# Expert-weight loads in `experts` moved from the SP queue to the GpSimd queue, with the load semaphores rearranged

A Trainium2 kernel in raw Bass, reviewed for correctness before it was run.

## The reference

~~~python
import numpy as np
import jax
import jax.numpy as jnp
def _softmax(x, axis=-1):
    return jax.nn.softmax(x, axis=axis)
def _gelu(x):
    return jax.nn.gelu(x, approximate=True)
def _silu(x):
    return jax.nn.silu(x)
def _sigmoid(x):
    return jax.nn.sigmoid(x)
def _layernorm(x, axis=-1, eps=1e-05):
    m = jnp.mean(x, axis=axis, keepdims=True)
    v = jnp.var(x, axis=axis, keepdims=True)
    return (x - m) / jnp.sqrt(v + eps)
def _scatter_add(tgt, idx, src, axis=0):
    return tgt.at[idx].add(src)
def _segment_sum(src, seg, n):
    return jax.ops.segment_sum(src, seg, n)
kernel_name = 'mk_perceiver_d1_seqx_r4_843d24'
def setup_inputs(seed: int=0):
    np.random.seed(seed)
    _w = jnp.asarray
    def _rec_inputs():
        import jax
        import jax.numpy as jnp
        _rk = jax.random.key(seed)
        x = -0.0002928 + 1 * jax.random.normal(jax.random.fold_in(_rk, 1), (32, 64, 256), jnp.float32)
        _lenS = 64 - jax.random.randint(jax.random.fold_in(_rk, 7), (32,), 0, max(1, 64 // 4) + 1, jnp.int32)
        _lenS2 = 1601 - jax.random.randint(jax.random.fold_in(_rk, 8), (32,), 0, max(1, 1601 // 4) + 1, jnp.int32)
        _ctx_768P = jax.random.normal(jax.random.fold_in(_rk, 11), (32, 16, 192), jnp.float32)
        _ctx_768c = jax.random.dirichlet(jax.random.fold_in(_rk, 511), 0.3 * jnp.ones((16,), jnp.float32), (32, 1601))
        _ctx_768t = jnp.einsum('bsk,bkd->bsd', _ctx_768c, _ctx_768P)
        _ctx_768t = _ctx_768t * jax.lax.rsqrt(jnp.mean(jnp.square(_ctx_768t)) + 1e-12) * 0.953939
        ctx_768 = 2.09791e-05 + 1.00001 * (_ctx_768t + 0.3 * jax.random.normal(jax.random.fold_in(_rk, 611), (32, 1601, 192), jnp.float32))
        return (x, ctx_768)
    x, ctx_768 = _rec_inputs()
    def _L0_xattn_setup():
        import jax, jax.numpy as jnp
        import numpy as np
        B, LQ, LKV = (2, 512, 512)
        C, CTX, H, DK = (256, 192, 16, 64)
        SCALE = DK ** (-0.5)
        key = jax.random.key(seed)
        kx, ky, kq, kkv, kp, kb = jax.random.split(key, 6)
        return {'x': jax.random.normal(kx, (B, LQ, C), dtype=jnp.float32), 'y': jax.random.normal(ky, (B, LKV, CTX), dtype=jnp.float32), 'Wq': jax.random.normal(kq, (C, H * DK), dtype=jnp.float32) * C ** (-0.5), 'Wkv': jax.random.normal(kkv, (CTX, 2 * H * DK), dtype=jnp.float32) * CTX ** (-0.5), 'Wproj': jax.random.normal(kp, (H * DK, C), dtype=jnp.float32) * (H * DK) ** (-0.5), 'bproj': jax.random.normal(kb, (C,), dtype=jnp.float32) * 0.01}
    _L0_xattn_all = _L0_xattn_setup()
    _L0_xattn_in = {k: v for k, v in _L0_xattn_all.items() if k in ('Wq', 'Wkv', 'Wproj', 'bproj')}
    del _L0_xattn_all
    def _L0_attn_setup():
        import jax, jax.numpy as jnp
        import numpy as np
        D_MODEL = 256
        D_STATE = 16
        D_CONV = 4
        EXPAND = 2
        D_INNER = EXPAND * D_MODEL
        DT_MIN, DT_MAX = (0.001, 0.1)
        BATCH, SEQ = (4, 512)
        def _silu(v):
            return v * jax.nn.sigmoid(v)
        key = jax.random.key(seed)
        ks = jax.random.split(key, 5)
        x = jax.random.normal(ks[0], (BATCH, SEQ, D_MODEL), jnp.float32)
        W_in = jax.random.normal(ks[1], (2 * D_INNER, D_MODEL), jnp.float32) / np.sqrt(D_MODEL)
        conv_w = jax.random.normal(ks[2], (D_INNER, D_CONV), jnp.float32) / np.sqrt(D_CONV)
        conv_b = jnp.zeros((D_INNER,), jnp.float32)
        W_xproj = jax.random.normal(ks[3], (2 * D_STATE + 1, D_INNER), jnp.float32) / np.sqrt(D_INNER)
        A_log = jnp.log(jnp.arange(1, D_STATE + 1, dtype=jnp.float32))
        D_param = jnp.ones((D_INNER,), jnp.float32)
        W_out = jax.random.normal(ks[4], (D_MODEL, D_INNER), jnp.float32) / np.sqrt(D_INNER)
        return dict(x=x, W_in=W_in, conv_w=conv_w, conv_b=conv_b, W_xproj=W_xproj, A_log=A_log, D_param=D_param, W_out=W_out)
    _L0_attn_all = _L0_attn_setup()
    _L0_attn_in = {k: v for k, v in _L0_attn_all.items() if k in ('W_in', 'conv_w', 'conv_b', 'W_xproj', 'A_log', 'D_param', 'W_out')}
    del _L0_attn_all
    def _L0_ffn_setup():
        import jax, jax.numpy as jnp
        import numpy as np
        H = 256
        DFF = 1024
        E = 8
        B = 8
        S = 128
        INIT_LAMBDA = 0.2
        key = jax.random.key(seed)
        ks = jax.random.split(key, 9)
        hidden_states = jax.random.normal(ks[0], (S, B, H), dtype=jnp.float32)
        gW1 = 0.01 * jax.random.normal(ks[1], (H, H), dtype=jnp.float32)
        gb1 = jnp.zeros((H,), dtype=jnp.float32)
        gW2 = 0.01 * jax.random.normal(ks[2], (E, H), dtype=jnp.float32)
        gb2 = jnp.full((E,), INIT_LAMBDA, dtype=jnp.float32)
        sc1 = 1.0 / np.sqrt(H)
        sc2 = 1.0 / np.sqrt(DFF)
        eW1 = sc1 * jax.random.normal(ks[3], (E, DFF, H), dtype=jnp.float32)
        eb1 = sc1 * jax.random.normal(ks[4], (E, DFF), dtype=jnp.float32)
        eW2 = sc2 * jax.random.normal(ks[5], (E, H, DFF), dtype=jnp.float32)
        eb2 = sc2 * jax.random.normal(ks[6], (E, H), dtype=jnp.float32)
        return {'hidden_states': hidden_states, 'gW1': gW1, 'gb1': gb1, 'gW2': gW2, 'gb2': gb2, 'eW1': eW1, 'eb1': eb1, 'eW2': eW2, 'eb2': eb2}
    _L0_ffn_all = _L0_ffn_setup()
    _L0_ffn_in = {k: v for k, v in _L0_ffn_all.items() if k in ('gW1', 'gb1', 'gW2', 'gb2', 'eW1', 'eb1', 'eW2', 'eb2')}
    del _L0_ffn_all
    return {'x': x, 'ctx_768': ctx_768, 'L0_xattn_Wq': _L0_xattn_in['Wq'], 'L0_xattn_Wkv': _L0_xattn_in['Wkv'], 'L0_xattn_Wproj': _L0_xattn_in['Wproj'], 'L0_xattn_bproj': _L0_xattn_in['bproj'], 'L0_attn_W_in': _L0_attn_in['W_in'], 'L0_attn_conv_w': _L0_attn_in['conv_w'], 'L0_attn_conv_b': _L0_attn_in['conv_b'], 'L0_attn_W_xproj': _L0_attn_in['W_xproj'], 'L0_attn_A_log': _L0_attn_in['A_log'], 'L0_attn_D_param': _L0_attn_in['D_param'], 'L0_attn_W_out': _L0_attn_in['W_out'], 'L0_ffn_gW1': _L0_ffn_in['gW1'], 'L0_ffn_gb1': _L0_ffn_in['gb1'], 'L0_ffn_gW2': _L0_ffn_in['gW2'], 'L0_ffn_gb2': _L0_ffn_in['gb2'], 'L0_ffn_eW1': _L0_ffn_in['eW1'], 'L0_ffn_eb1': _L0_ffn_in['eb1'], 'L0_ffn_eW2': _L0_ffn_in['eW2'], 'L0_ffn_eb2': _L0_ffn_in['eb2']}
def reference(x, ctx_768, L0_xattn_Wq, L0_xattn_Wkv, L0_xattn_Wproj, L0_xattn_bproj, L0_attn_W_in, L0_attn_conv_w, L0_attn_conv_b, L0_attn_W_xproj, L0_attn_A_log, L0_attn_D_param, L0_attn_W_out, L0_ffn_gW1, L0_ffn_gb1, L0_ffn_gW2, L0_ffn_gb2, L0_ffn_eW1, L0_ffn_eb1, L0_ffn_eW2, L0_ffn_eb2):
    import jax
    import jax.numpy as jnp
    def _L0_xattn_ref(x, y, Wq, Wkv, Wproj, bproj):
        import jax, jax.numpy as jnp
        import numpy as np
        B, LQ, LKV = (2, 512, 512)
        C, CTX, H, DK = (256, 192, 16, 64)
        SCALE = DK ** (-0.5)
        b, lq, _ = x.shape
        lkv = y.shape[1]
        q = (x @ Wq).reshape(b, lq, H, DK).transpose(0, 2, 1, 3)
        kv = (y @ Wkv).reshape(b, lkv, 2, H, DK).transpose(2, 0, 3, 1, 4)
        k, v = (kv[0], kv[1])
        atten = jax.nn.softmax(jnp.einsum('bhid,bhjd->bhij', q, k) * SCALE, axis=-1)
        res = jnp.einsum('bhij,bhjd->bhid', atten, v)
        res = res.transpose(0, 2, 1, 3).reshape(b, lq, H * DK)
        out = res @ Wproj + bproj
        return out
    def _L0_attn_ref(x, W_in, conv_w, conv_b, W_xproj, A_log, D_param, W_out):
        import jax, jax.numpy as jnp
        import numpy as np
        D_MODEL = 256
        D_STATE = 16
        D_CONV = 4
        EXPAND = 2
        D_INNER = EXPAND * D_MODEL
        DT_MIN, DT_MAX = (0.001, 0.1)
        BATCH, SEQ = (4, 512)
        def _silu(v):
            return v * jax.nn.sigmoid(v)
        b, l, d = x.shape
        xz = x @ W_in.T
        x_proj, z = jnp.split(xz, 2, axis=-1)
        xp = jnp.pad(x_proj, ((0, 0), (D_CONV - 1, 0), (0, 0)))
        x_conv = conv_b + sum((xp[:, k:k + l, :] * conv_w[:, k] for k in range(D_CONV)))
        x_conv = _silu(x_conv)
        x_dbl = x_conv @ W_xproj.T
        Bmat = x_dbl[..., :D_STATE]
        Cmat = x_dbl[..., D_STATE:2 * D_STATE]
        dt = jnp.clip(jax.nn.softplus(x_dbl[..., -1]), DT_MIN, DT_MAX)
        A = -jnp.exp(A_log)
        def step(h, inp):
            x_t, dt_t, B_t, C_t = inp
            dt_A = jnp.clip(dt_t[:, None] * A, -20.0, 0.0)
            A_bar = jnp.exp(dt_A)[:, None, :]
            B_bar = jnp.clip(dt_t[:, None] * B_t, -10.0, 10.0)[:, None, :]
            h = jnp.clip(A_bar * h + B_bar * x_t[:, :, None], -100.0, 100.0)
            y_t = jnp.einsum('bds,bs->bd', h, C_t)
            return (h, y_t)
        h0 = jnp.zeros((b, D_INNER, D_STATE), x.dtype)
        xs = (jnp.swapaxes(x_conv, 0, 1), jnp.swapaxes(dt, 0, 1), jnp.swapaxes(Bmat, 0, 1), jnp.swapaxes(Cmat, 0, 1))
        _, ys = jax.lax.scan(step, h0, xs)
        y = jnp.swapaxes(ys, 0, 1)
        y = y * _silu(z) + x_conv * D_param
        return y @ W_out.T
    def _L0_ffn_ref(hidden_states, gW1, gb1, gW2, gb2, eW1, eb1, eW2, eb2):
        import jax, jax.numpy as jnp
        import numpy as np
        H = 256
        DFF = 1024
        E = 8
        B = 8
        S = 128
        INIT_LAMBDA = 0.2
        x = jnp.transpose(hidden_states, (1, 0, 2))
        h = jax.nn.relu(jnp.einsum('bsh,oh->bso', x, gW1) + gb1)
        gate = jnp.einsum('bsh,eh->bse', h, gW2) + gb2
        g = gate.mean(axis=1)
        W1 = jnp.einsum('be,eoi->boi', g, eW1)
        b1 = g @ eb1
        W2 = jnp.einsum('be,eoi->boi', g, eW2)
        b2 = g @ eb2
        y = jax.nn.relu(jnp.einsum('bsi,boi->bso', x, W1) + b1[:, None, :])
        y = jnp.einsum('bsi,boi->bso', y, W2) + b2[:, None, :]
        return jnp.transpose(y, (1, 0, 2))
    x = x + _L0_xattn_ref(_layernorm(x, axis=-1), ctx_768, L0_xattn_Wq, L0_xattn_Wkv, L0_xattn_Wproj, L0_xattn_bproj)
    x = x + _L0_attn_ref(_layernorm(x, axis=-1), L0_attn_W_in, L0_attn_conv_w, L0_attn_conv_b, L0_attn_W_xproj, L0_attn_A_log, L0_attn_D_param, L0_attn_W_out)
    x = x + _L0_ffn_ref(_layernorm(x, axis=-1), L0_ffn_gW1, L0_ffn_gb1, L0_ffn_gW2, L0_ffn_gb2, L0_ffn_eW1, L0_ffn_eb1, L0_ffn_eW2, L0_ffn_eb2)
    return x
_drawn_inputs = setup_inputs
def setup_inputs(seed=0):
    import zlib
    import numpy as np
    out = dict(_drawn_inputs(seed))
    spreads = {'L0_attn_conv_b': (0.0, 0.1),
     'L0_attn_D_param': (1.0, 0.2),
     'L0_ffn_gb1': (0.0, 0.8),
     'L0_ffn_gb2': (0.20000000298023224, 0.2)}
    factors = {'L0_xattn_bproj': 5.882,
     'L0_ffn_gW1': 8.0,
     'L0_ffn_gW2': 3.131,
     'L0_ffn_eb1': 5.7,
     'L0_ffn_eb2': 4.317}
    for name, (base, spread) in spreads.items():
        noise = np.random.default_rng([zlib.crc32(name.encode()), seed]).standard_normal(out[name].shape)
        drawn = base * np.exp(spread * noise) if base else spread * noise
        out[name] = jnp.asarray(drawn.astype(out[name].dtype))
    for name, factor in factors.items():
        out[name] = (out[name] * factor).astype(out[name].dtype)
    return out
~~~

## The kernel before

This version passed the check below.

Parts that the change does not touch are left out, as marked.

~~~python
from contextlib import ExitStack
import numpy as np
import concourse.bass as bass
from concourse import mybir
F32 = mybir.dt.float32
F16 = mybir.dt.float16
ALU = mybir.AluOpType
ACT = mybir.ActivationFunctionType
AX_X = mybir.AxisListType.X
P = 128
B, T, C = 32, 64, 256
J, CTX = 1601, 192
H, DK = 16, 64
HP = H // 2
PAIR_TOK = 2 * T
NPAIR = B // 2
JT = J // P
JR = J - JT * P
JN = JT + 1
JD = P - JR
C1 = CTX - P
SCALE = DK ** -0.5
EPS = 1e-5
DI, DS, DC = 512, 16, 4
KD = DI // P
XD = 2 * DS + 1
E, DFF = 8, 1024
FT = DFF // P
NST = 4 * FT
def bank(psum, i, n=512):
    return psum[:, 512 * i:512 * i + n]
class LayerNorm:
    def __init__(self, nc, ctx, tag, X, ident, psum, xT, nhalf, xn=None, room=None):
        def sb(name, shape):
            return ctx.enter_context(nc.sbuf_tensor(f"{tag}_{name}", shape, F32))
        def sem(name):
            return ctx.enter_context(nc.semaphore(f"{tag}_{name}"))
# ... lines 38 to 113 left out
class GateRoom:
    def __init__(self, Q0, sem):
# ... lines 116 to 127 left out
        half = Q0[:, :, :, :].rearrange("p s b n -> p (s b n)")
        self.wnat_in, self.hi_cut, self.lo_cut = sem("wnat_first"), sem("ff_hi_cut"), sem("ff_lo_cut")
        self.rows_in = [sem(f"ff_rows_in{n}") for n in range(3)]
        self.cols = half[:, 4096:6144]
        self.wrow = [half[:, 6144 + 512 * h:6656 + 512 * h] for h in range(4)]
def halves_by_column(pool, nat, cols, st, room):
# ... lines 134 to 139 left out
    for h in range(4):
        ins = pool.tensor_tensor(v[:, h, 1], nat[:, h], v[:, h, 0], ALU.subtract)
    ins.then_inc(room.lo_cut, 1)
def turn_halves(sp, cols, rows, st, h, room):
    if h == 0:
        sp.wait_ge(room.lo_cut, st + 1)
    sp.dma_start_transpose(rows[h].rearrange("p (u n) -> p u n", u=4), cols[:, 512 * h:512 * h + 512])\
      .then_inc(room.rows_in[st % 3], 16)
# ... lines 148 to 176 left out
def build(nc, a, out):
    with ExitStack() as top:
        def sem(name):
            return top.enter_context(nc.semaphore(name))
        def tensor_in(ctx):
            def sb(name, shape, dt=F32):
                return ctx.enter_context(nc.sbuf_tensor(name, shape, dt))
            return sb
        sb = tensor_in(top)
        psum = top.enter_context(nc.psum_tensor("psum", [P, 8 * 512], F32))
        X = sb("X", [P, NPAIR, C])
# ... lines 188 to 190 left out
        XS = nc.dram_tensor("x_rows", (B * T, C), F32, kind="Internal").ap()
# ... lines 192 to 198 left out
def attention(nc, a, sem, tensor_in, psum, X, ident, nhalf, xT, Q0, ss):
    with ExitStack() as ctx:
# ... lines 201 to 207 left out
        Q = [Q0, sb("Q1", [P, 4, 2, H * T], F16)]
        yN = [sb(f"yN{i}", [P, JN, 2 * CTX], F16) for i in range(2)]
        yT = [sb(f"yT{i}", [P, 3, J + 1], F16) for i in range(2)]
        JH = 801
        PIECES, RING = 8, 3
# ... lines 213 to 222 left out
        OT = sb("OT", [P, HP, 2, 3, P], F16)
        R = [sb(f"R{i}", [P, 2, 4, PAIR_TOK], F16) for i in range(2)]
# ... lines 225 to 245 left out
        SB = 223
        psS = psum[:, SB:SB + J]
        CHUNKS = [(max(0, 512 * c - SB), min(J, 512 * (c + 1) - SB)) for c in range(4)]
# ... lines 249 to 253 left out
        CUTS = HP // 2
# ... lines 255 to 291 left out
        NT = 16 * NPAIR
        BEHIND = 2
# ... lines 294 to 910 left out
def state_space(nc, a, sem, tensor_in, psum, X, ident, nhalf, xT, XS, ss, room):
# ... lines 912 to 914 left out
    GB = P // DS
    NG = B // GB
    GT = GB * T
    TB = T // 8
    WIN = (2 * GB - 1) * DS
    XR = P
    with ExitStack() as ctx:
# ... lines 922 to 925 left out
        ABC = sb("ABC", [P, 3, NG, T])
# ... lines 927 to 937 left out
        with ExitStack() as cs:
# ... lines 939 to 967 left out
            PARTS = (slice(0, NG - 1), slice(NG - 1, NG))
# ... lines 969 to 1224 left out
        NHF = T // 4
        Wout = sb("Wout", [P, KD, C])
        m8 = sb("m8", [P, GB])
        LR = 4 * GB + 1
        LC = [sb(f"LC{n}", [P, NG, 4 * LR]) for n in range(2)]
# ... lines 1230 to 1237 left out
        LAG = 18
# ... lines 1239 to 1255 left out
        EARLY = (T - LAG) // KD
        THROUGH = (0, 1, 3, 5)
# ... lines 1258 to 1263 left out
        def _(sp):
# ... lines 1265 to 1267 left out
            with nc.allow_non_contiguous_dma(reason="small parameters"):
                sp.dma_start(room.gW2, a["gW2T"].rearrange("(k p) n -> p k n", p=P)).then_inc(gate_in, 16)
                sp.dma_start(room.gb1, a["gb1"].rearrange("(k p) -> p k", p=P)).then_inc(gate_in, 16)
                for q in range(8):
                    sp.dma_start(room.gb2[16 * q:16 * q + 16, :],
                                 a["gb2"].rearrange("(e o) -> e o", o=1)[:, None, :].to_broadcast([E, 2, 1])).then_inc(gate_in, 16)
            sp.dma_start(wnat0, a["WF"][0:E, :, 0:P].rearrange("e p n -> p e n")).then_inc(room.wnat_in, 16)
            sp.wait_ge(gate_in, 16 * 11)
            sp.wait_ge(ln.turned, 6)
# ... lines 1277 to 1299 left out
                if t % 4 == 3 and f:
                    gate(f - 1)
                if t >= LAG and (t - LAG) % KD == KD - 1:
                    add((t - LAG) // KD)
            def stats(pairs):
                dve.wait_ge(x2_added, pairs.stop)
                ln.pair_stats(dve, pairs)
            stats(range(0, 5))
            gate(NHF - 1)
            stats(range(5, EARLY))
            ln.pair_factors(dve, slice(0, EARLY), EARLY)
            add(EARLY)
            add(EARLY + 1)
            ln.pair_rows(dve, range(0, EARLY), 1)
            for p in range(EARLY + 2, NPAIR):
                add(p)
            stats(range(EARLY, NPAIR))
            ln.pair_factors(dve, slice(EARLY, NPAIR), NPAIR + 6)
            def sum_hidden(n):
                c, m = divmod(n, 2)
                dve.wait_ge(gate_relu, n + 1)
                dve.tensor_reduce(room.sums[:, m, 16 * c:16 * c + 16], Hr[n % 4].rearrange("p (t b) -> p t b", b=B), AX_X,
                                  ALU.add).then_inc(gate_sum, 1)
            ln.pair_rows(dve, range(EARLY, NPAIR), 2)
            for n in range(8):
                sum_hidden(n)
        @block.scalar
        def _(act):
            def copy_sums(f):
                act.wait_ge(y_done, 4 * f + 4)
                if f >= 2:
                    act.wait_ge(y_turned, f - 1)
                act.activation(ysb[f % 2][:, :], psY[f % 2], ACT.Copy).then_inc(ysb_kept, 1)
            for t in range(1, T):
                for g in range(NG):
                    act.wait_ge(clipped, NG * (t - 1) + g + 1)
                    act.activation(h1[g][:, :], hs[g][(t + 1) % 2][:, :], ACT.Copy,
                                   scale=dec[:, g, t:t + 1]).then_inc(h1_done, 1)
                    if t % 4 == 1 and g == 1 and t >= 4:
                        copy_sums(t // 4 - 1)
            copy_sums(NHF - 1)
            def relu(n):
                act.wait_ge(gate_h, n + 1)
                if n == 0:
                    act.wait_ge(h2_done, NG * T)
                if n >= 4:
                    act.wait_ge(gate_sum, n - 3)
                act.activation(Hr[n % 4], bank(psum, n % 2), ACT.Relu, bias=room.gb1[:, n % 2:n % 2 + 1])\
                   .then_inc(gate_relu, 1)
            for g in range(4):
                ln.keep(act, g)
            act.wait_ge(gate_in, 16 * 11)
            relu(0)
            relu(1)
            ln.keep(act, 4)
            relu(2)
            relu(3)
            for g in range(5, 8):
                ln.keep(act, g)
            for n in range(4, 8):
                relu(n)
        @block.gpsimd
        def _(pool):
            def own_c(f):
                if f >= 2:
                    pool.wait_ge(y_done, 4 * (f - 1))
                else:
                    pool.memset(LC[f][:, :, :], 0.0).then_inc(cleared, 1)
                    pool.wait_ge(m8_in, 16)
                    pool.wait_ge(cleared, f + 1)
                lc = LC[f % 2][:, :, :].rearrange("p g (t r) -> p g t r", r=LR)[:, :, :, 0:4 * GB]
                lc = lc.rearrange("p g t (b s) -> p g t b s", s=4)[:, :, :, :, 0]
                pool.tensor_tensor(lc, ABC[:, 1, :, 4 * f:4 * f + 4][:, :, :, None].to_broadcast([P, NG, 4, GB]),
                                   m8[:, :][:, None, None, :].to_broadcast([P, NG, 4, GB]), ALU.mult).then_inc(lc_done, 1)
            def through(i, g):
                z, x = (v[:, :, g * GT:(g + 1) * GT].rearrange("p k (b t) -> p k b t", b=GB)[:, :, :, i * 8:i * 8 + 8]
                        for v in (zs, xD))
                o = zt[:, :, i * 8 * B:(i + 1) * 8 * B].rearrange("p k (t b) -> p k b t", b=B)[:, :, g * GB:(g + 1) * GB, :]
                pool.wait_ge(gated, 2 * i + 2)
                pool.tensor_tensor(o, z, x, ALU.add).then_inc(y_ready, 1)
            for t in range(T):
                for g in range(NG):
                    pool.wait_ge(h2_done, NG * t + g + 1)
                    if t >= 2:
                        pool.wait_ge(y_done, t - 1)
                    pool.tensor_scalar(hs[g][t % 2][:, :], h2[g][:, :], 100.0, -100.0, ALU.min,
                                       ALU.max).then_inc(clipped, 1)
                f = t // 4
                if t < 2:
                    own_c(t)
                if t % 4 == 2 and 0 < f < NHF - 1:
                    own_c(f + 1)
                if t >= 12 and (t - 12) % 8 in THROUGH:
                    through((t - 12) // 8, THROUGH.index((t - 12) % 8))
            through(TB - 2, 3)
            for g in range(NG):
                through(TB - 1, g)
            ln.pair_power(pool, slice(0, EARLY), 1)
            ln.pair_power(pool, slice(EARLY, NPAIR), 2)
            pool.wait_ge(room.wnat_in, 16)
            pool.wait_ge(ln.turned, 4)
            halves_by_column(pool, wnat0, room.cols, 0, room)
        @block.tensor
        def _(pe):
            def spread_x(t):
                for g in range(NG):
                    if t:
                        pe.wait_ge(h2_done, NG * (t - 1) + g + 1)
                    pe.matmul(psU[g], sel[:, t % 8, :], Xtm[:, t // 8 + g * TB, :],
                              start=True, stop=True).then_inc(u_done, 1)
            def turn_sums(f):
                pe.wait_ge(ysb_kept, f + 1)
                if f:
                    pe.wait_ge(gated, f)
                for k in range(KD):
                    ins = pe.transpose(psT[:, k * P:(k + 1) * P], ysb[f % 2][:, k * P:(k + 1) * P], ident[:, :])
                ins.then_inc(y_turned, 1)
            def sums(t):
                f, s = divmod(t, 4)
                if s == 0:
                    pe.wait_ge(lc_done, f + 1)
                    if f >= 2:
                        pe.wait_ge(ysb_kept, f - 1)
                pe.wait_ge(clipped, NG * (t + 1))
                for g in range(NG):
                    ins = pe.matmul(psY[f % 2][32 * g:32 * g + 32, :], LC[f % 2][:, g, 32 * s:32 * s + 32],
                                    hs[g][t % 2][:, :], start=(s == 0), stop=(s == 3))
                ins.then_inc(y_done, 1)
            def output(n):
                p, k = divmod(n, KD)
                if k == 0:
                    if p == 0:
                        pe.wait_ge(wout_in, 16)
                    pe.wait_ge(y_ready, 4 * (p // 2) + 4)
                    if 0 < p < NPAIR - NG:
                        pe.wait_ge(x2_added, p)
                ins = pe.matmul(psW(p), zt[:, k, p * PAIR_TOK:(p + 1) * PAIR_TOK], Wout[:, k, :],
                                start=(k == 0), stop=(k == KD - 1))
                if k == KD - 1:
                    ins.then_inc(out_done, 1)
            pe.wait_ge(sel_in, 16 * 2 * GB)
            spread_x(0)
            for t in range(T):
                if t + 1 < T:
                    spread_x(t + 1)
                if t % 4 == 2 and t >= 4:
                    turn_sums(t // 4 - 1)
                if t >= LAG:
                    output(t - LAG)
                sums(t)
            turn_sums(NHF - 1)
            for n in range(T - LAG, NPAIR * KD):
                output(n)
            pe.wait_ge(gated, NHF)
            pe.wait_ge(x2_added, NPAIR - NG)
            def hidden(c):
                pe.wait_ge(ln.kept, 2 * c + 2)
                if c == 0:
                    pe.wait_ge(gate_in, 16 * 11)
                    pe.wait_ge(x2_added, NPAIR)
                for m in range(2):
                    n = 2 * c + m
                    if n >= 2:
                        pe.wait_ge(gate_relu, n - 1)
                    for k in range(2):
                        ins = pe.matmul(bank(psum, n % 2), room.gW1[:, k, m * P:(m + 1) * P], xT[:, k, c * 512:(c + 1) * 512],
                                        start=(k == 0), stop=(k == 1))
                    ins.then_inc(gate_h, 1)
            for g in range(4):
                ln.turn(pe, g)
            hidden(0)
            ln.turn(pe, 4)
            hidden(1)
            for g in range(5, 8):
                ln.turn(pe, g)
            hidden(2)
            hidden(3)
def experts(nc, a, out, sem, tensor_in, psum, X, ident, nhalf, xT, room):
    NQ = T // 4
    with ExitStack() as ctx:
        sb = tensor_in(ctx)
        W1 = [sb(f"W1_{k}", [P, T, P]) for k in range(2)]
        W2 = sb("W2", [P, T, C])
        wnat = [sb(f"wnat{n}", [P, E, P]) for n in range(2)]
        cols = [room.cols, sb("wcol", [P, 16 * P], F16)[:, :]]
        wrow1, wrow2 = sb("wrow1", [P, 16 * P], F16), sb("wrow2", [P, 8 * P], F16)
        rows = [room.wrow, [wrow1[:, 512 * h:512 * h + 512] for h in range(4)],
                [xT[:, k, B * T:].bitcast(F16) for k in range(2)] + [wrow2[:, 512 * h:512 * h + 512] for h in range(2)]]
        tiles = [[v.rearrange("p (v n) -> p v n", v=4) for v in parts] for parts in rows]
        hT = room.hT
        Gbd = [sb(f"Gbd{n}", [P, T, 2], F16) for n in range(2)]
        Gexp = sb("Gexp", [P, T, B], F16)
        eb1s = sb("eb1s", [P, DFF], F16)
        eb2s = sb("eb2s", [P, C], F16)
        own = sb("own", [P, 2])
        by_row = W1[1][:, 0, 0:32]
        first = sb("first", [P, 1])
        ghi = sb("ghi", [P, T], F16)
        glo = W1[1][:, 1, 0:T // 2].bitcast(F16)
        wnat_in = [sem(f"wnat_in{n}") for n in range(2)]
        w_small = sem("ff_w_small")
        eb_done, eb_clear = sem("eb_done"), sem("eb_clear")
        g_mm = sem("g_mm")
        g_step = sem("g_step")
        g_rows = sem("g_rows")
        mixed = [sem(f"mixed{i}") for i in range(2)]
        kept_even = sem("kept_even")
        kept_odd = sem("kept_odd")
        def load_natural(sp, st):
            ob, q = divmod(st, 4)
            if q < 2:
                src = a["WF"][0:E, :, q * DFF + ob * P:q * DFF + ob * P + P].rearrange("e p n -> p e n")
            else:
                src = a["WF"][E + ob].rearrange("p (e n) -> p e n", e=E)[:, :, (q - 2) * P:(q - 1) * P]
            sp.dma_start(wnat[st % 2][:, :, :], src).then_inc(wnat_in[st % 2], 16)
        def split(pool, st):
            pool.wait_ge(wnat_in[st % 2], 16 * ((st + 1) // 2))
            if st >= 2:
                pool.wait_ge(room.rows_in[(st - 2) % 3], 64 * ((st - 2) // 3) + 64)
            halves_by_column(pool, wnat[st % 2][:, :, :], cols[st % 2], st, room)
        hpre_all = sb("hpre", [P, 2, 512])
        hpre = [hpre_all[:, n, :] for n in range(2)]
        eb1r, eb2r = hpre_all[:, :, :].rearrange("p n c -> p (n c)"), room.eb2r
        gW2, gb2, hs = room.gW2, room.gb2, room.sums
        g32 = W1[0][:, 0, 0:T]
        gW2w = W2[:, 2:4, 0:P]
        wide = sem("wide")
        h_done = sem("h_done")
        hpre_kept = sem("hpre_kept")
        h_turned = sem("h_turned")
        h_kept = sem("h_kept")
        u_done = sem("u_done")
        added = sem("added")
        stored = sem("stored")
        QUADS = [range(2 * k, 2 * k + 2) for k in range(8)]
        block = ctx.enter_context(nc.Block())
        def mix_psum(n):
            return psum[:, 1024 * (n % 2):1024 * (n % 2) + 1024]
        def apply_bank(n):
            return bank(psum, 4 + n % 4)
        def mixed_out(st, u):
            s, cols = st % 4, slice(16 * u, 16 * u + 16)
            if s < 2:
                return W1[s][:, :, cols].rearrange("p t (g a) -> p t g a", a=2)
            return W2[:, :, (s - 2) * P + 16 * u:(s - 2) * P + 16 * u + 16].rearrange("p t (g a) -> p t g a", a=2)
        def mixed_in(n):
            return mix_psum(n).rearrange("p (g t a) -> p t g a", g=8, a=2)
        @block.sync
        def _(sp):
            for st in (1, 2):
                load_natural(sp, st)
            sp.wait_ge(eb_clear, 2)
            for q in range(3):
                sp.dma_start(eb1r[32 * q:32 * q + 16, :], a["eb1"][:, None, :].to_broadcast([E, 2, DFF])).then_inc(w_small, 16)
                sp.dma_start(eb2r[32 * q:32 * q + 16, :], a["eb2"][:, None, :].to_broadcast([E, 2, C])).then_inc(w_small, 16)
            for st in range(1, NST):
                if st >= 3:
                    for m in mixed:
                        sp.wait_ge(m, 4 * (st - 2))
                for i in range(4):
                    turn_halves(sp, cols[st % 2], rows[st % 3], st, i, room)
                if st + 2 < NST:
                    load_natural(sp, st + 2)
            to = out.rearrange("(b q j) c -> j b q c", q=NQ, j=4)
            for q in range(0, NQ, 4):
                sp.wait_ge(added, 8 * (FT - 1) + q // 2 + 2)
                for j in range(4):
                    sp.dma_start(to[j][:, q:q + 4, :], X[32 * j:32 * j + 32, q:q + 4, :]).then_inc(stored, 16)
            sp.wait_ge(stored, 16 * NQ)
        @block.gpsimd
        def _(pool):
            for m in range(2):
                pool.tensor_copy(gW2w[:, m, :].rearrange("p (q e a) -> p q e a", q=8, e=E),
                                 gW2[:, m, :][:, None, :, None].to_broadcast([P, 8, E, 2])).then_inc(wide, 1)
            for st in range(1, NST):
                split(pool, st)
        @block.tensor
        def _(pe):
            def mix(st, v):
                n = 4 * st + v
                if n == 0:
                    pe.wait_ge(g_step, 7)
                    pe.wait_ge(eb_done, 1)
                if v == 0:
                    pe.wait_ge(room.rows_in[st % 3], 64 * (st // 3) + 64)
                def step(i, pair):
                    h, g = divmod(i, 2)
                    for q in (2 * pair, 2 * pair + 1):
                        r = slice(32 * q, 32 * q + 32)
                        ins = pe.matmul(bank(psum, q)[:, P * h:P * h + P], tiles[st % 3][h][r, v, :],
                                        Gbd[g][r, :, :].rearrange("p t a -> p (t a)"), start=(g == 0), stop=(g == 1))
                    if i == 7:
                        ins.then_inc(mixed[pair], 1)
                early = 2 * (n % 2)
                if n:
                    pe.wait_ge(kept_even, n)
                for i in range(early):
                    step(i, 0)
                if n:
                    pe.wait_ge(kept_odd, n)
                for i in range(8):
                    if i + early < 8:
                        step(i + early, 0)
                    step(i, 1)
            def apply1(ob, q):
                G, r = divmod(q, 4)
                if ob == q == 0:
                    pe.wait_ge(g_rows, 3)
                    pe.wait_ge(eb_done, 5)
                if q == 0:
                    pe.wait_ge(kept_even, 16 * ob + 8)
                    pe.wait_ge(kept_odd, 16 * ob + 8)
                if r == 0 and ob:
                    pe.wait_ge(added, 8 * (ob - 1) + 4 + G + 1)
                ps = apply_bank(G)[:, r * P:(r + 1) * P]
                pe.matmul(ps, Gexp[0:96, 4 * q:4 * q + 4, :].rearrange("p t b -> p (t b)"), eb1s[0:96, ob * P:(ob + 1) * P],
                          start=True, stop=False)
                for k in range(2):
                    for j in range(4):
                        t = 4 * q + j
                        ins = pe.matmul(ps[32 * j:32 * j + 32, :], xT[:, k, t * B:(t + 1) * B], W1[k][:, t, :],
                                        start=False, stop=(k == 1))
                if r == 3:
                    ins.then_inc(h_done, 1)
            def turn(ob, G):
                pe.wait_ge(hpre_kept, 4 * ob + G + 1)
                for r in range(4):
                    ins = pe.transpose(apply_bank(G)[:, r * P:(r + 1) * P], hpre[G % 2][:, r * P:(r + 1) * P], ident[:, :])
                ins.then_inc(h_turned, 1)
            def apply2(ob, q):
                Q, r = divmod(q, 2)
                if q == 0:
                    pe.wait_ge(kept_even, 16 * ob + 16)
                    pe.wait_ge(kept_odd, 16 * ob + 16)
                if q % 4 == 0:
                    pe.wait_ge(h_kept, 4 * ob + q // 4 + 1)
                if r == 0:
                    if Q < 4:
                        pe.wait_ge(h_kept, 4 * ob + Q + 1)
                    else:
                        pe.wait_ge(added, 8 * ob + Q - 4 + 1)
                ps = apply_bank(4 + Q)[:, r * C:(r + 1) * C]
                if ob == 0:
                    pe.matmul(ps, Gexp[0:96, 4 * q:4 * q + 4, :].rearrange("p t b -> p (t b)"), eb2s[0:96, :],
                              start=True, stop=False)
                for j in range(4):
                    t = 4 * q + j
                    ins = pe.matmul(ps[32 * j:32 * j + 32, :], hT[:, t * B:(t + 1) * B], W2[:, t, :],
                                    start=(ob > 0), stop=True)
                if r == 1:
                    ins.then_inc(u_done, 1)
            def keep_clock(n):
                for _ in range(2 * n):
                    pe.matmul(apply_bank(2)[:, 0:2 * P], ident[:, :].bitcast(F16)[:, 0:P], ident[:, :].bitcast(F16), start=True, stop=True)
            pe.wait_ge(wide, 2)
            for m in range(2):
                ins = pe.matmul(psum[:, 1024:1024 + T], gW2w[:, m, :], hs[:, m, :], start=(m == 0), stop=(m == 1))
            ins.then_inc(g_mm, 1)
            for half in range(2 * FT + 1):
                ob, second = divmod(half, 2)
                for k in range(8):
                    if half < 2 * FT:
                        st, v = 2 * half + k // 4, k % 4
                        mix(st, v)
                    if half == 0:
                        keep_clock(3 if k % 2 == 0 else 5)
                    if second:
                        for q in QUADS[k]:
                            apply1(ob, q)
                        if k in (2, 4, 6):
                            turn(ob, k // 2 - 1)
                    elif ob:
                        if k == 0:
                            turn(ob - 1, 3)
                        for q in QUADS[k]:
                            apply2(ob - 1, q)
        @block.scalar
        def _(act):
            def keep_mixed(st, v):
                pair = v % 2
                act.wait_ge(mixed[pair], 4 * st + v + 1)
                act.activation(mixed_out(st, 2 * v + pair), mixed_in(pair), ACT.Copy)\
                   .then_inc(kept_odd if pair else kept_even, 1)
            def keep_pre(ob, G):
                act.wait_ge(h_done, 4 * ob + G + 1)
                if 4 * ob + G >= 2:
                    act.wait_ge(h_turned, 4 * ob + G - 1)
                act.activation(hpre[G % 2], apply_bank(G), ACT.Copy).then_inc(hpre_kept, 1)
            def keep_turned(ob, G):
                act.wait_ge(h_turned, 4 * ob + G + 1)
                act.activation(hT[:, 512 * G:512 * G + 512], apply_bank(G), ACT.Relu).then_inc(h_kept, 1)
            for half in range(2 * FT + 1):
                ob, second = divmod(half, 2)
                for k in range(8):
                    if half < 2 * FT:
                        st, v = 2 * half + k // 4, k % 4
                        keep_mixed(st, v)
                    if second:
                        if k in (2, 4, 6):
                            keep_turned(ob, k // 2 - 1)
                        if k % 2:
                            keep_pre(ob, k // 2)
                    elif ob and k == 0:
                        keep_turned(ob - 1, 3)
        @block.vector
        def _(dve):
            def keep_mixed(st, v):
                pair = 1 - v % 2
                dve.wait_ge(mixed[pair], 4 * st + v + 1)
                dve.tensor_copy(mixed_out(st, 2 * v + pair), mixed_in(pair)).then_inc(kept_odd if pair else kept_even, 1)
            def add(ob, Q):
                dve.wait_ge(u_done, 8 * ob + Q + 1)
                if ob:
                    dve.wait_ge(added, 8 * (ob - 1) + Q + 1)
                x = X[:, 2 * Q:2 * Q + 2, :].rearrange("p q c -> p (q c)")
                dve.tensor_tensor(x, apply_bank(4 + Q), x, ALU.add).then_inc(added, 1)
            def bias_rows(n):
                if n == 0:
                    dve.wait_ge(w_small, 16 * 6)
                s, r = ((eb1s, eb1r), (eb2s, eb2r))[n % 2]
                if n < 2:
                    dve.tensor_copy(s[0:96, :], r[0:96, :]).then_inc(eb_done, 1)
                else:
                    dve.wait_ge(eb_done, n)
                    dve.tensor_tensor(s[64:96, :], r[64:96, :], s[64:96, :], ALU.subtract).then_inc(eb_done, 1)
            def gate_rows(q):
                rows = slice(32 * q, 32 * q + 32)
                dve.tensor_scalar(Gexp[rows, :, :], (ghi, glo, ghi)[q][rows, :][:, :, None].to_broadcast([32, T, B]),
                                  first[rows, 0:1], None, ALU.mult).then_inc(g_rows, 1)
            dve.memset(eb1r[0:96, :], 0.0).then_inc(eb_clear, 1)
            dve.memset(eb2r[0:96, :], 0.0).then_inc(eb_clear, 1)
            dve.tensor_reduce(own[:, :], ident[:, :].rearrange("p (g a) -> p a g", a=2), AX_X, ALU.add).then_inc(g_step, 1)
            dve.tensor_reduce(by_row, ident[:, :].rearrange("p (q r) -> p r q", r=32), AX_X, ALU.add).then_inc(g_step, 1)
            dve.wait_ge(g_mm, 1)
            dve.tensor_scalar(g32, psum[:, 1024:1024 + T], 1.0 / B, gb2[:, 0:1], ALU.mult, ALU.add).then_inc(g_step, 1)
            dve.wait_ge(g_step, 3)
            dve.tensor_copy(ghi[:, :], g32).then_inc(g_step, 1)
            dve.wait_ge(g_step, 4)
            dve.tensor_tensor(glo, g32, ghi[:, :], ALU.subtract).then_inc(g_step, 1)
            dve.wait_ge(g_step, 5)
            for g, part in enumerate((ghi, glo)):
                dve.tensor_tensor(Gbd[g][:, :, :], part[:, :][:, :, None].to_broadcast([P, T, 2]),
                                  own[:, :][:, None, :].to_broadcast([P, T, 2]), ALU.mult).then_inc(g_step, 1)
            dve.tensor_reduce(first[:, :], by_row[:, 0:16].rearrange("p (e a) -> p a e", a=2)[:, 0:1, :], AX_X,
                              ALU.add).then_inc(eb_done, 1)
            dve.wait_ge(eb_done, 1)
            for half in range(2 * FT + 1):
                ob, second = divmod(half, 2)
                for k in range(8):
                    if half < 2 * FT:
                        st, v = 2 * half + k // 4, k % 4
                        keep_mixed(st, v)
                    if half == 0 and k < 3:
                        gate_rows(k)
                    if half == 0 and 3 <= k < 7:
                        bias_rows(k - 3)
                    if ob and not second:
                        for Q in range(QUADS[k].start // 2, QUADS[k].stop // 2):
                            add(ob - 1, Q)
def kernel(**inputs):
    import concourse.bacc as bacc
    from concourse.bass_utils import run_bass_kernel_spmd
    given = {k.removeprefix("L0_"): np.asarray(v) for k, v in inputs.items()}
    Wkv, ctx = given["xattn_Wkv"], given["ctx_768"]
    HD = H * DK
    wk, wv = (w.T.reshape(HP, 2, DK, CTX) for w in (Wkv[:, :HD], Wkv[:, HD:]))
    WkS = np.zeros((2, DK, HP, 2, 2 * P), np.float32)
    WvS = np.zeros((2, DK, HP, 3, P), np.float32)
    for h2 in range(2):
        k, v = wk[:, h2].transpose(1, 0, 2), wv[:, h2].transpose(1, 0, 2)
        WkS[h2, :, :, h2, :CTX] = k
        WkS[h2, :, :, h2, CTX:] = k[:, :, P:]
        WvS[h2, :, :, h2] = v[:, :, :P]
        WvS[h2, :, :, 2, h2 * C1:(h2 + 1) * C1] = v[:, :, P:]
    WxT, side = given["attn_W_xproj"].T, P - DS
    Wx = np.concatenate([WxT[:, :2 * DS], np.repeat(WxT[:, 2 * DS:], P - 2 * DS, axis=1)], axis=1)
    spread = np.zeros((P, 3, P + side), np.float32)
# ... lines 1777 to 1783 left out
    arrays = {
# ... lines 1785 to 1792 left out
        "Wx": Wx, "spread": spread, "A_log8": np.tile(given["attn_A_log"], P // DS).reshape(P, 1), "Dp": given["attn_D_param"],
# ... lines 1794 to 1802 left out
    a = {k.removeprefix("in_"): nc.dram_tensor(k, v.shape, mybir.dt.from_np(v.dtype), kind="ExternalInput").ap() for k, v in arrays.items()}
    out = nc.dram_tensor("out_0", (B * T, C), F32, kind="ExternalOutput").ap()
# ... lines 1805 to 1808 left out
~~~

## The change

The natural-layout weight tiles `wnat` for steps 3 to 31 are now fetched by GpSimd, right after it has finished splitting the tile that used the same slot. The fetch then no longer sits on SP behind the wait for `mixed` and the four transposing DMAs of the step. SP still fetches steps 1 and 2 at the start of the block, and these count on a new semaphore, `wnat_12`. The pair `wnat_in` is left to the GpSimd loads alone, with the wait values in `split` shifted to match.

~~~diff
--- before.py
+++ after.py
@@ -1496,25 +1496,29 @@
         first = sb("first", [P, 1])
         ghi = sb("ghi", [P, T], F16)
         glo = W1[1][:, 1, 0:T // 2].bitcast(F16)
         wnat_in = [sem(f"wnat_in{n}") for n in range(2)]
+        wnat_12 = sem("wnat_12")
         w_small = sem("ff_w_small")
         eb_done, eb_clear = sem("eb_done"), sem("eb_clear")
         g_mm = sem("g_mm")
         g_step = sem("g_step")
         g_rows = sem("g_rows")
         mixed = [sem(f"mixed{i}") for i in range(2)]
         kept_even = sem("kept_even")
         kept_odd = sem("kept_odd")
-        def load_natural(sp, st):
+        def load_natural(sp, st, landed):
             ob, q = divmod(st, 4)
             if q < 2:
                 src = a["WF"][0:E, :, q * DFF + ob * P:q * DFF + ob * P + P].rearrange("e p n -> p e n")
             else:
                 src = a["WF"][E + ob].rearrange("p (e n) -> p e n", e=E)[:, :, (q - 2) * P:(q - 1) * P]
-            sp.dma_start(wnat[st % 2][:, :, :], src).then_inc(wnat_in[st % 2], 16)
+            sp.dma_start(wnat[st % 2][:, :, :], src).then_inc(landed, 16)
         def split(pool, st):
-            pool.wait_ge(wnat_in[st % 2], 16 * ((st + 1) // 2))
+            if st < 3:
+                pool.wait_ge(wnat_12, 16 * st)
+            else:
+                pool.wait_ge(wnat_in[st % 2], 16 * ((st - 1) // 2))
             if st >= 2:
                 pool.wait_ge(room.rows_in[(st - 2) % 3], 64 * ((st - 2) // 3) + 64)
             halves_by_column(pool, wnat[st % 2][:, :, :], cols[st % 2], st, room)
         hpre_all = sb("hpre", [P, 2, 512])
@@ -1546,9 +1550,9 @@
             return mix_psum(n).rearrange("p (g t a) -> p t g a", g=8, a=2)
         @block.sync
         def _(sp):
             for st in (1, 2):
-                load_natural(sp, st)
+                load_natural(sp, st, wnat_12)
             sp.wait_ge(eb_clear, 2)
             for q in range(3):
                 sp.dma_start(eb1r[32 * q:32 * q + 16, :], a["eb1"][:, None, :].to_broadcast([E, 2, DFF])).then_inc(w_small, 16)
                 sp.dma_start(eb2r[32 * q:32 * q + 16, :], a["eb2"][:, None, :].to_broadcast([E, 2, C])).then_inc(w_small, 16)
@@ -1557,10 +1561,8 @@
                     for m in mixed:
                         sp.wait_ge(m, 4 * (st - 2))
                 for i in range(4):
                     turn_halves(sp, cols[st % 2], rows[st % 3], st, i, room)
-                if st + 2 < NST:
-                    load_natural(sp, st + 2)
             to = out.rearrange("(b q j) c -> j b q c", q=NQ, j=4)
             for q in range(0, NQ, 4):
                 sp.wait_ge(added, 8 * (FT - 1) + q // 2 + 2)
                 for j in range(4):
@@ -1572,8 +1574,11 @@
                 pool.tensor_copy(gW2w[:, m, :].rearrange("p (q e a) -> p q e a", q=8, e=E),
                                  gW2[:, m, :][:, None, :, None].to_broadcast([P, 8, E, 2])).then_inc(wide, 1)
             for st in range(1, NST):
                 split(pool, st)
+                if st + 2 < NST:
+                    pool.wait_ge(room.lo_cut, st + 1)
+                    load_natural(pool, st + 2, wnat_in[st % 2])
         @block.tensor
         def _(pe):
             def mix(st, v):
                 n = 4 * st + v
~~~

## The check

The check is the build for the chip, then a run in the instruction-level simulator with its race detector on. The run must end, and the outputs must be finite and agree with the reference within bounds. The ways it can end:

A. it passes
B. a data race: two accesses to the same memory (SBUF, PSUM or DRAM) that nothing orders, a PSUM bank conflict among them
C. a semaphore race: a wait that different increments can meet, or an increment or clear that is not ordered with a wait and can change what the wait sees
D. deadlock or hang: instructions wait on each other for ever, whether the build finds the cycle, the simulator stops, or the run times out
E. NaN or inf turns up in an output or on the way
F. wrong values: finite, but they differ from the reference by more than the check allows
G. a read of memory that was never written or still holds another tile's data, or an access out of bounds
H. the build refuses the kernel: no space, an operand or instruction that the hardware rules do not allow, or a check of the builder such as low-precision accumulation
I. the chip stops the program with an error

## The review, before the run

**First loads, steps 1 and 2 (least trusted).** SP runs `for st in (1, 2): load_natural(sp, st, wnat_12)`. Step 1 fills `wnat[1]` and step 2 fills `wnat[0]`. Both add 16 to `wnat_12`, and SP waits on nothing between them. The next wait, `sp.wait_ge(eb_clear, 2)`, comes after both and concerns other buffers. Both loads are therefore in flight together.

On the reader's side, `split(pool, 1)` does `pool.wait_ge(wnat_12, 16 * st)`, which is a wait for 16 out of a possible 32. Each transfer has 128 partitions as its slowest dimension on both sides, so it is spread over 16 DMA engines that each post +1. Eight engines done with both loads already give 16, with half of `wnat[1]` not landed. If load 2 finishes first, 16 is also reached.

The Trainium skill, "DMA: Bandwidth & Descriptors", says completion is not FIFO per issuing engine. It asks for one semaphore per in-flight slot, because a later DMA's increments can fill an earlier one's count. So the wait for 16 does not identify load 1. `halves_by_column` could then read `wnat[1]` while load 1 is still writing it.

The old code kept the loads apart: step 1 on `wnat_in[1]` and step 2 on `wnat_in[0]`, each waited to 16. `split(pool, 2)` waits for 32, the full total, and is sound. No other line orders load 1 before the first split. `room.rows_in` is waited on only from step 2, and there for step 0.

**Other shared DMA semaphores.** `w_small` is waited at 16·6, `gate_in` at 16·11, and `rows_in` at multiples of 64 that cover all four transposes of a step. Each of these waits for a whole group. The wait on `wnat_12` at 16 is the only one in the shown code that stops partway through a group in flight.

**GpSimd loads, counts.** After `split(st)`, load st+2 increments `wnat_in[st % 2]`, which has the same parity as st+2.
- Step 3 waits 16·1 on `wnat_in[1]`, step 4 waits 16·1 on `wnat_in[0]`, and step 5 waits 32.
- The last odd step, 31, waits 240; loads 3, 5, …, 31 are 15 loads, or 240.
- The last even step, 30, waits 224; loads 4, …, 30 are 14 loads, or 224.
- Load st+2 is issued only after `split(st)` has waited for load st, so each `wnat_in` has at most one load in flight.

**Reuse of `wnat`.** `pool.wait_ge(room.lo_cut, st + 1)` precedes the load. `lo_cut` is 1 from step 0, in the earlier block, plus one per split, so the value means that the subtract of step st is complete. This is the same guard that SP used through `turn_halves`. Keeping the wait although both sides are on GpSimd is right, since a DMA is not held back by unfinished compute.

**`cols` and `rows`.** Their guards are unchanged: `rows_in` for step st-2 before rewriting `cols`, and `mixed` at 4·(st-2) before rewriting `rows`.

**Deadlock.** GpSimd waits for its own `hi_cut` and `lo_cut`, for SP's loads of steps 1 and 2 and its own later loads, and for the turns of step st-2. SP waits for `lo_cut` of step st and for mixing through step st-3. Every dependency goes to the same or an earlier step, and load st+2 needs only split st. No cycle.

**Build and layout.** The DMA keeps its F32 source and tile and its contiguous 128-element runs, so it needs no cast and is legal on the GpSimd queue. At 1024 runs of 512 bytes, each engine gets about 64 descriptors per side. No buffer grows; one semaphore is added. The SP transposes beside plain GpSimd loads form only one transposing stream.

**Numerics, uninitialised reads, PSUM.** Values and access patterns are unchanged, and PSUM is not touched.

A detector that checks which increments can satisfy a wait should stop at `wnat_12` ≥ 16. If it reports the consequence instead, it would be a race on `wnat[1]`.

A 9%, B 6%, C 79%, D 2%, E 0.5%, F 0.5%, G 1%, H 1.5%, I 0.5%.

Forecast: C

## The result

The version failed with a semaphore race.

~~~text
SemaphoreRace: Pool (I-35943) waits for semaphore $236 wnat_12 >= 16, which can be met by SP (I-35695) (incremented it to 16) and also by SP (I-35696) (incremented it to 32): on hardware the wait may pass after either.
~~~

## The repair

A later version passed the same check. Against the failing version:

~~~diff
--- before.py
+++ after.py
@@ -1491,37 +1491,37 @@
         Gexp = sb("Gexp", [P, T, B], F16)
         eb1s = sb("eb1s", [P, DFF], F16)
         eb2s = sb("eb2s", [P, C], F16)
         own = sb("own", [P, 2])
         by_row = W1[1][:, 0, 0:32]
         first = sb("first", [P, 1])
         ghi = sb("ghi", [P, T], F16)
         glo = W1[1][:, 1, 0:T // 2].bitcast(F16)
         wnat_in = [sem(f"wnat_in{n}") for n in range(2)]
-        wnat_12 = sem("wnat_12")
+        wnat_12 = [sem(f"wnat_first{n}") for n in (1, 2)]
         w_small = sem("ff_w_small")
         eb_done, eb_clear = sem("eb_done"), sem("eb_clear")
         g_mm = sem("g_mm")
         g_step = sem("g_step")
         g_rows = sem("g_rows")
         mixed = [sem(f"mixed{i}") for i in range(2)]
         kept_even = sem("kept_even")
         kept_odd = sem("kept_odd")
         def load_natural(sp, st, landed):
             ob, q = divmod(st, 4)
             if q < 2:
                 src = a["WF"][0:E, :, q * DFF + ob * P:q * DFF + ob * P + P].rearrange("e p n -> p e n")
             else:
                 src = a["WF"][E + ob].rearrange("p (e n) -> p e n", e=E)[:, :, (q - 2) * P:(q - 1) * P]
             sp.dma_start(wnat[st % 2][:, :, :], src).then_inc(landed, 16)
         def split(pool, st):
             if st < 3:
-                pool.wait_ge(wnat_12, 16 * st)
+                pool.wait_ge(wnat_12[st - 1], 16)
             else:
                 pool.wait_ge(wnat_in[st % 2], 16 * ((st - 1) // 2))
             if st >= 2:
                 pool.wait_ge(room.rows_in[(st - 2) % 3], 64 * ((st - 2) // 3) + 64)
             halves_by_column(pool, wnat[st % 2][:, :, :], cols[st % 2], st, room)
         hpre_all = sb("hpre", [P, 2, 512])
         hpre = [hpre_all[:, n, :] for n in range(2)]
         eb1r, eb2r = hpre_all[:, :, :].rearrange("p n c -> p (n c)"), room.eb2r
         gW2, gb2, hs = room.gW2, room.gb2, room.sums
@@ -1545,19 +1545,19 @@
             s, cols = st % 4, slice(16 * u, 16 * u + 16)
             if s < 2:
                 return W1[s][:, :, cols].rearrange("p t (g a) -> p t g a", a=2)
             return W2[:, :, (s - 2) * P + 16 * u:(s - 2) * P + 16 * u + 16].rearrange("p t (g a) -> p t g a", a=2)
         def mixed_in(n):
             return mix_psum(n).rearrange("p (g t a) -> p t g a", g=8, a=2)
         @block.sync
         def _(sp):
             for st in (1, 2):
-                load_natural(sp, st, wnat_12)
+                load_natural(sp, st, wnat_12[st - 1])
             sp.wait_ge(eb_clear, 2)
             for q in range(3):
                 sp.dma_start(eb1r[32 * q:32 * q + 16, :], a["eb1"][:, None, :].to_broadcast([E, 2, DFF])).then_inc(w_small, 16)
                 sp.dma_start(eb2r[32 * q:32 * q + 16, :], a["eb2"][:, None, :].to_broadcast([E, 2, C])).then_inc(w_small, 16)
             for st in range(1, NST):
                 if st >= 3:
                     for m in mixed:
                         sp.wait_ge(m, 4 * (st - 2))
                 for i in range(4):
~~~

## Why

**The fault.** SP starts the block with `for st in (1, 2): load_natural(sp, st, wnat_12)`. Inside `load_natural`, `sp.dma_start(wnat[st % 2][:, :, :], src).then_inc(landed, 16)` starts one transfer per trip. Trip st = 1 fills `wnat[1]`, trip st = 2 fills `wnat[0]`, and each adds 16 to the single semaphore `wnat_12`. SP waits on nothing between the two trips. Its next wait, `sp.wait_ge(eb_clear, 2)`, comes after both.

The reader is `split` on GpSimd, with `pool.wait_ge(wnat_12, 16 * st)`. For st = 1 the threshold is 16, out of a total of 32. For st = 2 it is 32. Only the first can produce the wait for 16 in the message.

**How the message arises.** The two DMAs can be in flight together, and nothing fixes which one counts first. In the simulated run one increment took the semaphore to 16 and the next to 32. The tool names both, SP (I-35695) and SP (I-35696), as able to meet the wait. The consecutive numbers fit the two trips of the SP loop, where no other SP instruction stands between the loads.

A wait for 16 therefore does not mean that load 1 has landed. If load 2 completes first, 16 is reached while `wnat[1]` is still being written, and `halves_by_column` can read it too early. The wait for 32 in `split(pool, 2)` is sound, because it needs both loads in full. The message does not name it.

The version before the change did not have this ambiguity. It put step 1 on `wnat_in[1]` and step 2 on `wnat_in[0]`, each waited to 16. The change merged two transfers with different readers into one counter.

**The repair.** `wnat_12 = [sem(f"wnat_first{n}") for n in (1, 2)]` gives each load its own semaphore. `load_natural(sp, st, wnat_12[st - 1])` makes load 1 count on the first and load 2 on the second. `pool.wait_ge(wnat_12[st - 1], 16)` then waits for the full 16 of exactly one DMA.

On each of these semaphores there is one increment of 16 and one wait for 16, so no other transfer can meet the wait. This cures the ordering and does more than silence the checker: the value waited for now implies that the right tile has landed. All three changed lines belong to the cure, and the repair contains nothing else.

**What stays.** The GpSimd loads for steps 3 to 31, the wait on `room.lo_cut` before each of them, and the shifted threshold `16 * ((st - 1) // 2)` all survive unchanged in the version that passed. They were not the fault. On each of the two `wnat_in` semaphores, from st = 3 on, load st + 2 is issued only after `split(st)` has waited for the previous one; loads 3 and 4 are the first on theirs.

**What the evidence does not settle.** The run does not show wrong values or an actual early read. In the simulated order the increments came one after the other. Whether a data race on `wnat[1]` would have been reported had this check been absent is not run.

## On a chip

Yes, it could do harm: the DMA page of the Trainium skill reports, from trn2, partitions of a fresh chunk read stale when two in-flight DMAs shared one semaphore, because the later one's early engine completions filled the count. Here `split(pool, 1)` could cut stale bytes of `wnat[1]` into `cols[1]`, which would give silently wrong weights. No run on a chip is shown, so how often it would happen is open.

## The review in hindsight

The forecast was right, and it named the wait that the tool names. The deciding step was to set the threshold against the group total: "a wait for 16 out of a possible 32", joined to the finding that "SP waits on nothing between them".

It also drew the line between the two waits on the same semaphore: `split(pool, 2)` waits for the full total and is sound, `split(pool, 1)` is not. The counts for the GpSimd loads (240 for step 31, 224 for step 30, one load in flight per `wnat_in`) are borne out, since the repair leaves those lines alone and passes. No real flaw stands out.

## What to carry to other kernels

When a change gathers several DMAs onto one semaphore, list how many can be in flight together and compare each wait with their full total. A wait below that total does not identify the transfer it was meant for, even when one queue issued them all in order. Give each in-flight buffer its own semaphore, or wait for the whole group before reading any of it. Where a counter is shared in sequence, check that each DMA is issued only after the previous one on it has been waited for, as with the `wnat_in` loads here.
